# A change to a kernel

A Trainium2 kernel in raw Bass. Each change is traced through the code before it is run; then its result is given, and at the end why.

## The inputs

From the reference program:

~~~python
kernel_name = 'mk_conv_attn_hybrid_d2_conv_nchw256_r4_2a9b12'
~~~

The reference program's inputs, by name, type and shape:

~~~text
x: float32 [32, 64, 48, 48]
L0_conv_Wc: float32 [64, 64]
L0_conv_bc: float32 [64]
L1_attn_W_in: float32 [296, 64]
L1_attn_conv_w: float32 [160, 4]
L1_attn_conv_b: float32 [160]
L1_attn_dt_bias: float32 [8]
L1_attn_A_log: float32 [8]
L1_attn_Dp: float32 [8]
L1_attn_gnorm_w: float32 [128]
L1_attn_norm_w: float32 [64]
L1_attn_W_out: float32 [64, 128]
L1_ffn_gate_w: float32 [64, 8]
L1_ffn_gate_b: float32 [8]
L1_ffn_w1: float32 [8, 64, 256]
L1_ffn_b1: float32 [8, 256]
L1_ffn_w2: float32 [8, 256, 64]
L1_ffn_b2: float32 [8, 64]
~~~

## The kernel

This version passes the check below. Parts that the changes do not touch are left out, as marked.

~~~python
from contextlib import ExitStack
from math import gcd
import concourse.bass as bass
# ... lines 4 to 9 stand in the diff
ACT = mybir.ActivationFunctionType
AX = mybir.AxisListType.X
P = 128
C = 64
HEADS = 8
HD = 16
NS = 16
DI = HEADS * HD
XBC = DI + 2 * NS
ZX = XBC + DI + HEADS
E = 8
FF = 256
XF_SCALE = 256.0
PB = 384
PAD = 2
# ... lines 25 to 30 stand in the diff
    T = x.shape[2] * x.shape[3]
    TILES = T // P
    NPB = T // PB
    QP = TILES // 2
    UNITS = NPB * QP
# ... lines 36 to 41 left out
    with ExitStack() as ctx:
        def sb(name, shape, dt=F32):
# ... lines 44 to 50 left out
        ident = sb("ident", [P, P])
        tri_le = sb("tri_le", [P, P])
        tri_gt = sb("tri_gt", [P, P])
# ... lines 54 to 63 left out
        bc_b = sb("bc_b", [P, C])
        cb_b = sb("cb_b", [P, XBC])
        dtb_b = sb("dtb_b", [P, HEADS])
        nega_b = sb("nega_b", [P, HEADS])
        dp_b = sb("dp_b", [P, HEADS])
# ... lines 69 to 75 stand in the diff
        psum = ctx.enter_context(nc.psum_tensor("psum", [P, 8, 512], F32))
        filled = sem("filled")
        FILLS = E + 1
        def zeros(eng, d, r0, n):
            return eng.dma_start(d[bass.ds(r0, n), :].rearrange("(p r) c -> p (r c)", p=P).rearrange("p (r c) -> p r c", c=ZW),
# ... lines 81 to 84 left out
        with ExitStack() as c0:
# ... lines 86 to 96 left out
            c_pool = c0.enter_context(nc.semaphore("c_pool"))
# ... lines 98 to 100 left out
            with nc.Block() as block:
# ... lines 102 to 113 left out
                def _(sp):
                    sp.wait_ge(c_pool, 12)
                    with nc.allow_non_contiguous_dma(reason="small constants"):
                        for dst, src in loads:
                            sp.dma_start(dst, src).then_inc(c_load, 16)
                    sp.wait_ge(c_load, 16 * len(loads))
                @block.gpsimd
                def _(pool):
# ... lines 122 to 131 left out
                    pool.iota(eights[:, :], pattern=[[-1, E]], base=E, channel_multiplier=0,
                              allow_small_or_imprecise_dtypes=True).then_inc(c_pool, 1)
                    pool.wait_ge(c_pool, 12)
                    pool.affine_select(out=ident[:, :], in_=ident[:, :], compare_op=ALU.not_equal, fill=1.0, base=0,
                                       pattern=[[-1, P]], channel_multiplier=1).then_inc(c_pool, 1)
                    pool.affine_select(out=tri_le[:, :], in_=tri_le[:, :], compare_op=ALU.is_ge, fill=0.0, base=0,
                                       pattern=[[1, P]], channel_multiplier=-1).then_inc(c_pool, 1)
                    pool.affine_select(out=tri_gt[:, :], in_=tri_gt[:, :], compare_op=ALU.is_gt, fill=0.0, base=0,
                                       pattern=[[-1, P]], channel_multiplier=1).then_inc(c_pool, 1)
                    pv = pair[:, :].rearrange("p (g k) -> p g k", k=2)
                    pool.affine_select(out=pv, in_=pv, compare_op=ALU.not_equal, fill=0.5, base=0,
                                       pattern=[[-2, P // 2], [0, 2]], channel_multiplier=1).then_inc(c_pool, 1)
                    pool.wait_ge(c_pool, 16)
                    pool.affine_select(out=pv, in_=pv, compare_op=ALU.not_equal, fill=0.5, base=-1,
                                       pattern=[[-2, P // 2], [0, 2]], channel_multiplier=1).then_inc(c_pool, 1)
                @block.tensor
                def _(pe):
                    pe.wait_ge(c_load, 16 * len(loads))
                    pe.wait_ge(c_pool, 17)
                    pe.transpose(psum[0:C, 0, 0:C], wci[:, :], ident[0:C, 0:C])
                    for k, w in ((0, P), (1, P), (2, ZX - 2 * P)):
                        pe.transpose(psum[0:C, 1, k * P:k * P + w], win[0:w, k, :], ident[0:w, 0:w])
                    pe.transpose(psum[0:DI, 2, 0:C], wout[:, :], ident[0:C, 0:C]).then_inc(c_pe, 1)
                @block.scalar
                def _(act):
                    act.wait_ge(c_load, 16 * len(loads))
                    act.activation(al[:, :], al[:, :], ACT.Exp).then_inc(c_act, 1)
                    act.wait_ge(c_dve, 2)
                    w = nobody.shape[1]
                    act.dma_start(id_d.rearrange("(p r w) c -> p r (w c)", p=P, w=w),
                                  nobody[:, :].unsqueeze(1).to_broadcast([P, FB, w])).then_inc(filled, 16)
                    fill_rows(act, range(E // 2))
                @block.vector
                def _(dve):
# ... lines 166 to 172 left out
                    for h in (0, 1):
                        rows = slice(C * h, C * h + C)
# ... lines 175 to 177 left out
                    for h in (0, 1):
                        rows = slice(C * h, C * h + C)
# ... lines 180 to 185 left out
                    for h in (0, 1):
                        rows = slice(C * h, C * h + C)
                        dve.tensor_tensor(wa[rows, 0:XBC], wt[rows, 0:XBC], cwb[rows, :, 3 - h], ALU.mult)
                        dve.tensor_tensor(wb[rows, :], wt[rows, 0:XBC], cwb[rows, :, 1 - h], ALU.mult)
        with ExitStack() as c1:
            def sb1(name, shape, dt=F32):
                return c1.enter_context(nc.sbuf_tensor(name, shape, dt))
            names = []
            def sem1(name):
                s = c1.enter_context(nc.semaphore(name))
                names.append(s)
                return s
            xd = sb1("xd", [P, T])
            xf = sb1("xf", [P, T])
            st = [sb1(f"st{k}", [P, T], F16) for k in range(2)]
# ... lines 201 to 215 left out
            tmp = sb1("tmp", [P, T])
            x2 = sb1("x2", [P, T + 2 * PAD])
            gm = x2[:, 2 * PAD:2 * PAD + T].rearrange("p (t c) -> p t c", c=P)
# ... lines 219 to 221 left out
            dts = sb1("dts", [P, 6, TILES, HEADS])
            dec = sb1("dec", [P, 3, TILES, HEADS])
            xp = sb1("xp", [P, TILES, DI + HD])
            yi = sb1("yi", [P, TILES, DI])
            tok3 = yi[:, 0:TILES // 2, :].rearrange("p t (h c) -> p (t h) c", c=C)
            xn = yi[:, TILES // 2:TILES, :].rearrange("p t (h c) -> p (t h) c", c=C)
            GROUPS4 = [(g, min(4, TILES - g)) for g in range(0, TILES, 4)]
            NG4 = len(GROUPS4)
# ... lines 230 to 244 stand in the diff
            S = {n: sem1(n) for n in (
                "qk", "rel", "sq_act", "sq_dve", "av", "o_out",
# ... lines 247 to 261 stand in the diff
                    pool.memset(x2[:, 0:PAD + 1], 0.0)
                    pool.memset(xp[:, :, DI:DI + HD], 0.0)
                    for t in (states[:, :, :], b_t[:, :, :], c_t[:, :, :, :]):
                        pool.memset(t, 0.0)
                    pool.memset(tok3, 0.0)
                    pool.memset(slot_s[:, :], int(BIG))
# ... lines 268 to 273 stand in the diff
                    sp.dma_start(xd[C:P, :], x_d[0]).then_inc(x_in, 16)
                    sp.wait_ge(x_in, 32)
            def clear():
                ids = sorted(s.num for s in names)
                assert ids == list(range(ids[0], ids[0] + len(ids)))
                nc.all_engine_barrier()
                nc.sync.sem_clear(range(ids[0], ids[-1] + 1))
                nc.all_engine_barrier()
            clear()
            def bt(ap, n):
# ... lines 284 to 295 stand in the diff
            def plan(ssm, pre):
                prep = []
                if pre:
                    prep = [[("gn0", 0)], [("gn0", 1)], ["gn1"], ["gn2"], ["gn4"]] + [[("hh", k)] for k in range(4)]
                    h = len(prep)
# ... lines 301 to 309 left out
                seq = []
                if ssm:
                    ips = [("ip", k) for k in range(TILES)]
                    scat = [("scat", k) for k in range(TILES)]
                    for k in range(NG4 + 5):
# ... lines 315 to 324 left out
                        if 5 <= k:
                            g, n = GROUPS4[k - 5]
                            for t in range(g, g + n):
                                seq += [ips[t], scat[t]]
                    seq += ["sp1", "skip", ("bc", 0), ("bc", 1), "sp2", ("bc", 2), ("bc", 3), "sp3", ("bc", 4), ("xp", 0), ("xp", 1)]
                    for k in range(NG4):
# ... lines 331 to 338 stand in the diff
                        if k >= 1:
                            seq += [("in", k - 1)]
                    seq += ["yib"]
                    AFTER = [[], ["yz"], ["ysq"], ["ytr"], ["yvar"], ["op"], ["cen2"], ["sq2"], ["var2"], [], ["xl2"], [], ["tt"]]
# ... lines 343 to 346 left out
                    for c in range(TILES + 2):
                        if c < TILES:
                            seq += [("d", 2 * c)]
                        if c >= 2:
                            seq += [("yy", c - 2)]
# ... lines 352 to 359 stand in the diff
                        if c >= 1:
                            seq += next_prep()
                    for i in sorted(steps):
                        seq += steps[i]
                    seq += ["lg", "rk"]
                prep = sum(prep, [])
                seq += prep
                seq = [(x, 0) if isinstance(x, str) else x for x in seq]
                total = sum(WEIGHT[name] for name, _ in seq)
                at_unit = [[] for _ in range(UNITS)]
                turn = {}
                done = 0.0
# ... lines 372 to 386 left out
            def iteration(bi, par, conv, ssm, pre, nxt):
                at_unit, turn, on_dve = plan(ssm, pre)
# ... lines 389 to 393 left out
                me, ot = par, 1 - par
# ... lines 395 to 397 left out
                with nc.Block() as block:
                    @block.sync
                    def _(sp):
                        if conv and not ssm:
# ... lines 402 to 407 stand in the diff
                        if pre and nxt is not None:
                            sp.wait_ge(S["gt_done"], NG4)
                            sp.dma_start(xd[0:C, :], x_d[nxt]).then_inc(x_in, 16)
                            sp.dma_start(xd[C:P, :], x_d[nxt]).then_inc(x_in, 16)
                            sp.wait_ge(x_in, 32)
                        if ssm:
                            sp.wait_ge(t2_out, 32)
                    @block.gpsimd
                    def _(pool):
# ... lines 417 to 419 left out
                        def power(dst, src, ready, done, k=0):
                            pool.wait_ge(ready, k + 1)
                            pool.tensor_tensor(dst, src, half[:, 0:dst.shape[-1]], ALU.pow).then_inc(done, 1)
# ... lines 423 to 425 left out
                        def stage(name, k):
# ... lines 427 to 451 left out
                            elif name == "skip":
                                pool.wait_ge(scattered, bi * (32 * TILES))
                                pool.wait_ge(S["silu_done"], TILES)
                                pool.tensor_tensor(heads(yi[:, :, :]), xv,
                                                   dp_b[:, :].unsqueeze(1).unsqueeze(3).to_broadcast([P, TILES, HEADS, HD]),
                                                   ALU.mult).then_inc(S["skip_done"], 1)
                            elif name == "xp":
                                w = group(k)
# ... lines 460 to 473 stand in the diff
                                yf = yi[:, :, :].rearrange("p t c -> p (t c)")
                                pool.tensor_tensor(yf, yf, tmp[:, :], ALU.add).then_inc(S["yi_base"], 1)
                            elif name == "yz":
                                w = group(k)
                                pool.wait_ge(S["y_done"], w.stop)
# ... lines 479 to 492 left out
                    def _(pe):
# ... lines 494 to 513 left out
                        def mm(o, a, b, **kw):
                            return pe.matmul(o, a, b, start=True, stop=True, skip_group_check=True)
                        def stage(name, k):
# ... lines 517 to 547 left out
                            elif name == "ip":
# ... lines 549 to 552 left out
                                ins = pe.matmul(bank[:, 0:XBC], x2[:, o - 2:o - 2 + P], wb[:, :], start=False, stop=True,
                                                skip_group_check=True)
                            elif name == "bc":
                                g, n = GROUPS4[k]
                                pe.wait_ge(S["silu_done"], TILES)
                                for j in range(g, g + n):
                                    r, _ = tile_at(j)
                                    mm(bank[r:r + 2 * NS, 0:P], xbc[:, j, DI:XBC], ident[:, :])
                                    ins = mm(bank[r:r + NS, P:2 * P], xbc[:, j, DI + NS:XBC], ident[:, :])
                            elif name == "cum":
                                pe.wait_ge(S["a_done"], 1)
                                af = dts[:, 5].rearrange("p t h -> p (t h)")
# ... lines 565 to 570 stand in the diff
                                ins = mm(bank[:, 0:n * P], b_t[:, k, :], c_t[:, k, 0:n, :].rearrange("p t c -> p (t c)"))
                            elif name == "ds":
                                pe.wait_ge(S["xpp_done"], k + 1)
                                g, n = GROUPS4[k]
                                for j in range(g, g + n):
                                    ins = mm(bank[0:NS, (j - g) * P:(j - g + 1) * P], xbc[:, j, DI:DI + NS],
                                             tmp[:, j * P:(j + 1) * P])
                            elif name == "in":
                                g, n = GROUPS4[k]
                                if g + n - 1 >= 1:
                                    pe.wait_ge(S["state_done"], g + n - 1)
# ... lines 582 to 590 stand in the diff
                                    q, r = h % 4, h // 4
                                    ins = mm(bank[32 * q:32 * q + 32, r * P:(r + 1) * P], xp[:, k, HD * h:HD * h + 2 * HD],
                                             el[k % 2][:, h, :])
                            elif name == "yy":
                                pe.wait_ge(S["yts_done"], k + 1)
# ... lines 596 to 613 left out
                            elif name == "lg":
                                pe.wait_ge(S["t3t"], NG4)
# ... lines 616 to 625 left out
                            ins.then_inc(full[b], 1)
# ... lines 627 to 641 left out
                    def _(act):
# ... lines 643 to 655 left out
                        def bank(name, k):
                            ap, b, used = bank_of(name, k)
                            act.wait_ge(full[b], used + 1)
                            return ap, free[b]
                        def stage(name, k):
                            if name == "hh":
                                act.wait_ge(S["gn_ready"], 1)
                                rows, dst = ((slice(0, C), st[ot]), (slice(C, P), sw[ot]))[k % 2]
# ... lines 664 to 673 left out
                            elif name == "gx":
# ... lines 675 to 679 left out
                                act.activation(xd[:, g * P:(g + n) * P], ps[:, 0:n * P], ACT.Copy).then_inc(fr, 1)
# ... lines 681 to 685 left out
                            elif name == "xt":
                                g, n = PAIRS[k]
                                ps, _ = bank(name, k)
# ... lines 689 to 694 left out
                            elif name == "nrm":
# ... lines 696 to 698 left out
                                act.activation(gt[ot][:, g:g + n, :], gx[:, g:g + n, C:P], ACT.Square).then_inc(S["gsq_done"], 1)
# ... lines 700 to 704 left out
                            elif name == "sp1":
                                act.wait_ge(S["sp_in"], 1)
                                act.activation(dts[:, 2], dts[:, 1], ACT.Exp).then_inc(S["sp_exp"], 1)
                            elif name == "sp2":
                                act.wait_ge(S["sp_u"], 1)
                                act.activation(dts[:, 4], dts[:, 3], ACT.Ln).then_inc(S["sp_ln"], 1)
                            elif name == "bc":
                                r = 32 * GROUPS4[k][1]
                                ps, _ = bank(name, k)
                                act.activation(b_t[0:r, k, :], ps[0:r, 0:P], ACT.Copy).then_inc(S["bt_done"], 1)
                            elif name == "cum":
                                ps, fr = bank(name, k)
                                act.activation(dec[:, :, :, :].rearrange("p k t h -> p (k t h)"), ps[:, 0:3 * TILES * HEADS],
                                               ACT.Exp).then_inc(fr, 1)
# ... lines 719 to 724 stand in the diff
                                act.activation(el[c % 2][:, 4 * hf:4 * hf + 4, :].rearrange("p h t -> p (h t)"), ps, ACT.Exp)\
                                   .then_inc(fr, 1)
                                if hf:
                                    b, used = turn[name, k] % 3, turn[name, k] // 3
                                    act.wait_ge(free[b], used + 1)
                                    act.sem_inc(S["exp_done"], 1)
                            elif name == "yt":
                                if k >= 1:
                                    act.wait_ge(full[turn["yy", k - 1] % 3], turn["yy", k - 1] // 3 + 1)
                                ps, fr = bank(name, k)
                                act.activation(yts[:, :, :].rearrange("p r t -> p (r t)"), ps[:, 0:2 * P], ACT.Copy).then_inc(fr, 1)
                                b, used = turn[name, k] % 3, turn[name, k] // 3
                                act.wait_ge(free[b], used + 1)
                                act.sem_inc(S["yts_done"], 1)
# ... lines 739 to 743 left out
                            elif name == "ytr":
                                g, n = GROUPS4[k]
                                ps, fr = bank(name, k)
                                act.activation(yt_sb[:, g * P:(g + n) * P], ps[:, 0:n * P], ACT.Copy).then_inc(fr, 1)
# ... lines 748 to 755 left out
                            elif name == "tt":
                                g, n = PAIRS[k]
                                ps, fr = bank(name, k)
                                act.activation(tmp[:, (2 * g + n) * P:(2 * g + 2 * n) * P], ps[:, 0:n * P], ACT.Copy).then_inc(fr, 1)
# ... lines 760 to 762 left out
                            elif name == "lg":
                                act.wait_ge(S["sh_done"], 1)
                                act.activation(rt[:, 1], rt[:, 0], ACT.Exp).then_inc(S["pexp"], 1)
# ... lines 766 to 781 left out
                    def _(dve):
                        chain = [0]
                        def link(ins):
                            chain[0] += 1
                            ins.then_inc(dve_s, 1)
                            dve.wait_ge(dve_s, chain[0])
                        def bank(name, k):
                            ap, b, used = bank_of(name, k)
                            dve.wait_ge(full[b], used + 1)
                            return ap, free[b]
# ... lines 792 to 812 left out
                        def stage(name, k):
# ... lines 814 to 862 left out
                            elif name == "xl1":
# ... lines 864 to 869 left out
                                dve.tensor_tensor(xl[:, w, :], xl[:, w, :], bt(col[:, 4, w], C), ALU.mult).then_inc(S["xl_done"], 1)
                            elif name == "xn":
# ... lines 872 to 874 left out
                                dve.tensor_tensor(xn[:, w, :], xl[:, w, :], bt(col[:, 6, w], C), ALU.mult).then_inc(S["xn_done"], 1)
                            elif name == "xt":
# ... lines 877 to 884 left out
                                dve.engine_nop().then_inc(S["x2_d"], 1)
                                dve.engine_nop().then_inc(fr, 1)
                            elif name == "ip":
                                ps, _ = bank(name, k)
# ... lines 889 to 891 left out
                            elif name == "sp1":
                                dve.wait_ge(S["proj_d"], TILES)
                                link(dve.tensor_scalar(dts[:, 1], dts[:, 0], -1.0, None, ALU.mult))
                                dve.tensor_tensor(dts[:, 1], dts[:, 1], dts[:, 0], ALU.min).then_inc(S["sp_in"], 1)
                            elif name == "sp2":
                                dve.wait_ge(S["sp_exp"], 1)
                                dve.tensor_scalar(dts[:, 3], dts[:, 2], 1.0, None, ALU.add).then_inc(S["sp_u"], 1)
                                dve.wait_ge(S["sp_u"], 1)
                                link(dve.scalar_tensor_tensor(out=dts[:, 2], in0=dts[:, 3], scalar=-1.0, in1=dts[:, 2],
                                                              op0=ALU.add, op1=ALU.subtract))
                                link(dve.reciprocal(dts[:, 1], dts[:, 3]))
                                link(dve.tensor_tensor(dts[:, 2], dts[:, 2], dts[:, 1], ALU.mult))
                            elif name == "sp3":
                                dve.wait_ge(S["sp_ln"], 1)
# ... lines 906 to 913 stand in the diff
                                dve.wait_ge(S["xp_done"], k + 1)
                                dve.tensor_tensor(three(tmp, TILES)[:, w, :].rearrange("p t (h d) -> p t h d", h=HEADS),
                                                  xp[:, w, 0:DI].rearrange("p t (h d) -> p t h d", h=HEADS),
                                                  bt(dec[:, 1, w], HD), ALU.mult).then_inc(S["xpp_done"], 1)
                            elif name == "bc":
                                ps, fr = bank(name, k)
                                dve.wait_ge(S["bt_done"], k + 1)
# ... lines 921 to 924 left out
                                dve.engine_nop().then_inc(fr, 1)
                                dve.engine_nop().then_inc(S["ct_done"], 1)
                            elif name == "g":
                                g, n = GROUPS4[k]
                                ps, fr = bank(name, k)
                                dve.tensor_tensor(gm[:, g:g + n, :], three(ps, n), mid(tri_le[:, :], n, P), ALU.mult).then_inc(fr, 1)
                                dve.wait_ge(fr, turn[name, k] // 3 + 1)
                            elif name == "st":
                                g, n = GROUPS4[k]
                                ps, fr = bank("ds", k)
                                if k == 0:
                                    dve.wait_ge(S["dec_done"], 1)
                                for j in range(g, min(g + n, TILES - 1)):
# ... lines 938 to 944 left out
                                    dve.tensor_tensor(states[r1:r1 + NS, s1, :], ps[0:NS, (j - g) * P:(j - g + 1) * P],
                                                      sdec[r:r + NS, :], ALU.add).then_inc(S["state_done"], 1)
                                dve.wait_ge(S["state_done"], min(g + n, TILES - 1))
                                dve.engine_nop().then_inc(fr, 1)
                            elif name == "in":
                                g, n = GROUPS4[k]
                                ps, fr = bank(name, k)
                                link(dve.tensor_tensor(
                                    tmp[:, g * P:(g + n) * P].rearrange("p (t h d) -> p (t h) d", t=n, h=HEADS),
                                    ps[:, 0:n * P].rearrange("p (t h d) -> p (t h) d", t=n, h=HEADS),
                                    bt(dec[:, 0, g:g + n, :].rearrange("p t h -> p (t h)"), HD), ALU.mult))
                                dve.engine_nop().then_inc(fr, 1)
                                dve.engine_nop().then_inc(S["inter_d"], 1)
                            elif name == "m":
                                dve.wait_ge(S["exp_done"], k + 1)
                                e_ = el[k % 2]
                                dve.tensor_tensor(e_[:, :, :], e_[:, :, :], mid(gm[:, k, :], HEADS, P), ALU.mult)\
                                   .then_inc(S["m_done"], 1)
                            elif name == "yy":
                                if k == 0:
                                    dve.wait_ge(S["yi_base"], 1)
                                ps, fr = bank(name, k)
                                yv = yi[:, k, :].rearrange("p (h d) -> p h d", h=HEADS)
                                dve.tensor_tensor(yv, yv, ps[:, 0:2 * P].rearrange("p (h d) -> p h d", d=32)[:, :, 0:HD], ALU.add)\
                                   .then_inc(S["y_done"], 1)
                                dve.wait_ge(S["y_done"], k + 1)
                                dve.engine_nop().then_inc(fr, 1)
                            elif name == "yvar":
# ... lines 973 to 975 left out
                                dve.tensor_scalar(col[:, 1, w], col[:, 1, w], 1.0 / DI, 1e-5, ALU.mult, ALU.add).then_inc(S["yvar"], 1)
                            elif name == "op":
                                if k == 0:
                                    dve.wait_ge(S["res_done"], NG4)
# ... lines 980 to 984 left out
                                dve.wait_ge(fr, turn[name, k] // 3 + 1)
                                dve.tensor_tensor(tok2[:, w, :], tok2[:, w, :], res[:, w, :], ALU.add).then_inc(S["t2_done"], 1)
# ... lines 987 to 993 left out
                            elif name == "xl2":
                                w = group(k)
                                dve.wait_ge(S["pow2"], k + 1)
                                dve.tensor_tensor(tok3[:, w, :], tok3[:, w, :], bt(col[:, 4, w], C), ALU.mult).then_inc(S["t3_done"], 1)
                            elif name == "lg":
                                ps, fr = bank(name, k)
                                link(dve.tensor_tensor(rt[:, 0], three(ps, TILES, E), mid(gb_b[:, :], TILES, E), ALU.add))
                                dve.engine_nop().then_inc(fr, 1)
                                link(dve.tensor_reduce(col[:, 2, :], rt[:, 0], AX, ALU.max))
                                link(dve.tensor_tensor(rt[:, 0], rt[:, 0], bt(col[:, 2, :], E), ALU.subtract))
                                dve.engine_nop().then_inc(S["sh_done"], 1)
# ... lines 1005 to 1056 left out
            with nc.Block() as block:
                @block.gpsimd
                def _(pool):
                    scatter(pool, range(TILES))
                    pool.wait_ge(scattered, (B + 1) * 32 * TILES)
            nc.all_engine_barrier()
        with ExitStack() as c2:
# ... lines 1064 to 1071 left out
            HT = NT // 2
# ... lines 1073 to 1081 left out
            xt = sb2("xt", [P, 2, HT * P])
# ... lines 1083 to 1106 left out
            def rows(sp, e, s):
                sp.dma_start(xin[:, s % 3], buf_d[bass.ds(e * STRIDE + s * FBLK, FBLK), :]
                             .rearrange("(p t) c -> p t c", p=P)).then_inc(e_x[s % 3], 16)
            with nc.Block() as block:
                @block.vector
                def _(dve):
                    dve.memset(w1s[:, :, :], 0.0)
                    dve.memset(yo[:, :, :, :], 0.0)
                    dve.memset(who_all[:, 0:LAG, :], int(BIG))
                @block.sync
                def _(sp):
                    sp.dma_start(b2_b[:, :, :], b2.partition_broadcast(P)).then_inc(e_w, 16)
                    sp.dma_start(who_all[:, LAG:LAG + E * FB, :], id_d.rearrange("(s p t) c -> p s (t c)", p=P, t=NT))\
                      .then_inc(e_w, 16)
                    for h in (0, 1):
                        sp.dma_start(w1_all[C * h:C * h + C, :, :], w1.rearrange("e c f -> c e f")).then_inc(e_w, 16)
                        sp.dma_start(w2_all[:, :, h, :], w2[:, h * P:(h + 1) * P, :].rearrange("e f c -> f e c")).then_inc(e_w, 16)
                    for s in range(AHEAD):
                        rows(sp, 0, s)
                    sp.wait_ge(e_w, 16 * 6)
                    for s in range(AHEAD):
                        sp.wait_ge(e_x[s], 16)
# ... lines 1129 to 1131 left out
            with nc.Fori(0, E) as e:
                with nc.Block() as block:
                    @block.sync
                    def _(sp):
                        for s in range(AHEAD, FB):
                            sp.wait_ge(e_xt, s - 2)
                            rows(sp, e, s)
                        for k in range(AHEAD):
                            last = max(range(k, FB, 3))
                            sp.wait_ge(e_xt, last + 1)
                            rows(sp, (e + 1) % E, k)
                        for k in range(AHEAD):
                            sp.wait_ge(e_x[k], 16 * len(range(k, FB, 3)))
                    @block.gpsimd
                    def _(pool):
                        pool.tensor_copy(who[:, :, :], who_all[:, bass.ds(e * FB, FB), :]).then_inc(e_who, 1)
                        pool.wait_ge(e_who, 1)
                        for i in range(FB):
                            if i >= LAG:
                                pool.wait_ge(e_yo, 2 * (i - LAG + 1))
                            scatter_rows(pool, i)
                        for k in range(YB):
                            if EY[k]:
                                pool.wait_ge(e_y[k], e * EY[k] + EY[k])
                    @block.tensor
                    def _(pe):
# ... lines 1158 to 1209 left out
                    def _(act):
# ... lines 1211 to 1235 left out
                    def _(dve):
# ... lines 1237 to 1263 left out
            with nc.Block() as block:
                @block.gpsimd
                def _(pool):
                    pool.tensor_copy(who[:, 0:LAG, :], who_all[:, E * FB:E * FB + LAG, :]).then_inc(e_who, 1)
                    pool.wait_ge(e_who, 1)
                    for i in range(LAG):
                        scatter_rows(pool, i)
                    for k in range(YB):
                        if SCAT[:LAG].count(k):
                            pool.wait_ge(e_y[k], E * EY[k] + 16 * NT * SCAT[:LAG].count(k))
            clear2()
        with ExitStack() as c3:
# ... lines 1276 to 1288 left out
            of = sb3("of", [P, 2, TILES // 2, P])
# ... lines 1290 to 1298 left out
            with nc.Block() as block:
                @block.vector
                def _(dve):
                    for k, v in enumerate((1e4, -1e4, 0.0)):
                        dve.memset(subst[:, k, :], v)
            clear3()
            with nc.Fori(0, B // NB) as it:
                with nc.Block() as block:
                    @block.gpsimd
                    def _(pool):
                        def times_gain(n):
                            y = yg[:, n % R]
                            pool.wait_ge(g_t[n % R], 32 * (n // R + 1))
                            gv = gain[:, bass.ds(it * (NB * TILES) + n * TILES, TILES)]
                            pool.tensor_tensor(y, y, bt(gv, C), ALU.mult).then_inc(g_mul, 1)
                        times_gain(0)
                        for n in range(NB):
                            if n + 1 < NB:
                                times_gain(n + 1)
                            pool.wait_ge(g_fix, n + 1)
                            pool.tensor_tensor(t2[:, n % R], t2[:, n % R], yg[:, n % R], ALU.add).then_inc(g_sum, 1)
                    @block.sync
                    def _(sp):
                        for n in range(NB):
                            if n >= R:
                                sp.wait_ge(g_tr, n - R + 1)
                            for dst, src in ((yg, y_d), (t2, t2_d)):
                                sp.dma_start(dst[:, n % R], src[bass.ds(it * (NB * T) + n * T, T), :]
                                             .rearrange("(t p) c -> p t c", p=P)).then_inc(g_t[n % R], 16)
                    @block.scalar
                    def _(act):
                        for n in range(NB):
                            act.wait_ge(g_tr, n + 1)
                            if n >= 2:
                                act.wait_ge(g_o[n % 2], 32 * (n // 2))
                            b0 = 3 * (n % 2)
                            flat = psum[:, b0:b0 + 3, :].rearrange("p b n -> p (b n)")
                            act.activation(of[:, n % 2].rearrange("p j t -> p (j t)"), flat[:, 0:TILES * C], ACT.Copy)\
                               .then_inc(g_of, 1)
                            act.wait_ge(g_of, n + 1)
                            od = out_d[bass.ds(it * NB + n, 1), :, :].rearrange("b c (j h t) -> (b c) j h t", h=2, t=P)
                            for h in (0, 1):
                                act.dma_start(od[:, :, h, :], of[C * h:C * h + C, n % 2]).then_inc(g_o[n % 2], 16)
                        for k in (0, 1):
                            if k < NB:
                                act.wait_ge(g_o[k], 32 * len(range(k, NB, 2)))
                    @block.tensor
                    def _(pe):
                        for n in range(NB):
                            pe.wait_ge(g_sum, n + 1)
                            if n >= 2:
                                pe.wait_ge(g_of, n - 1)
                            for j in range(TILES // 2):
                                ins = pe.transpose(psum[:, 3 * (n % 2) + j // 4, (j % 4) * P:(j % 4 + 1) * P],
                                                   t2[:, n % R, 2 * j:2 * j + 2, :].rearrange("p t c -> p (t c)"), ident[:, :])
                            ins.then_inc(g_tr, 1)
                    @block.vector
                    def _(dve):
                        chain = [0]
                        def link(ins):
                            chain[0] += 1
                            ins.then_inc(g_ch, 1)
                            dve.wait_ge(g_ch, chain[0])
                        for n in range(NB):
                            y = yg[:, n % R]
                            dve.wait_ge(g_mul, n + 1)
                            if n >= 1:
                                dve.wait_ge(g_fix, n)
                            for op, limit, to in ((ALU.is_gt, FLT_MAX, 0), (ALU.is_lt, -FLT_MAX, 1)):
                                link(dve.tensor_scalar(msk[:, :, :], y, limit, None, op))
                                link(dve.copy_predicated(y, msk[:, :, :], subst[:, to:to + 1, :].to_broadcast([P, TILES, C])))
                            link(dve.tensor_tensor(msk[:, :, :], y, y, ALU.not_equal))
                            dve.copy_predicated(y, msk[:, :, :], subst[:, 2:3, :].to_broadcast([P, TILES, C])).then_inc(g_fix, 1)
# ... lines 1372 to 1375 left out
def kernel(**inputs):
# ... lines 1377 to 1386 left out
    shape = inputs['x'].shape
# ... lines 1388 to 1391 left out
~~~

## The check

Each version is built for the chip and then run in the instruction-level simulator with its race detector on. The run must end, and the outputs must be finite and agree with the reference within bounds. A version can fail by a data race, a semaphore race, a deadlock, NaN or inf, wrong values, a read of memory that it has not written, or a refusal by the build. The simulator fills memory that was never written with NaN and refuses most reads of bytes that still belong to an earlier tile.

## Change 1, to the kernel above

~~~diff
--- before.py
+++ after.py
@@ -4,6 +4,7 @@
 from concourse import mybir
 F32 = mybir.dt.float32
 F16 = mybir.dt.float16
+BF16 = mybir.dt.bfloat16
 I32 = mybir.dt.int32
 U32 = mybir.dt.uint32
 ALU = mybir.AluOpType
@@ -25,6 +26,9 @@
 BIG = 1.0e6
 FBLK = 768
 FLT_MAX = 3.4028234663852886e38
+PIECES = 3
+LOG_FLUSH = -104.0
+LATE = -16384.0
 def build(nc, x, Wc, bc, W_in, conv_w, conv_b, dt_bias, A_log, Dp, gnorm_w, norm_w, W_out,
           gate_w, gate_b, w1, b1, w2, b2, out):
     B = x.shape[0]
@@ -69,7 +73,7 @@
         gb_b = sb("gb_b", [P, E])
         b1_c = sb("b1_c", [P, E, 2])
         carry = sb("carry", [P, E])
-        ZW = gcd(PB, T * C // P)
+        ZW = gcd(PB // 2, T * C // P)
         zero = sb("zero", [P, ZW])
         nobody = sb("nobody", [P, E * FBLK // P], I32)
         gain = sb("gain", [P, B * TILES])
@@ -230,15 +234,30 @@
             b_t = sb1("b_t", [P, NG4, P])
             c_t = sb1("c_t", [P, NG4, 4, P])
             states = sb1("states", [P, NG4, P])
-            sdec = sb1("sdec", [P, P])
-            at = [sb1(f"at{k}", [P, HEADS, P]) for k in range(2)]
+            LANES = -(-TILES // 4)
+            LANE_GROUPS = [(g, min(4, LANES - g)) for g in range(0, LANES, 4)]
+            dl = sb1("dl", [P, LANES, P], BF16)
+            dr = sb1("dr", [P, LANES, HEADS, P], BF16)
+            row = sb1("row", [P, 3], I32)
+            rowf = sb1("rowf", [P, 6])
+            head = sb1("head", [P, HEADS])
+            delta = sb1("delta", [P, HEADS])
+            late = sb1("late", [P, P], BF16)
+            ident_h = sb1("ident_h", [P, P], BF16)
             el = [sb1(f"el{k}", [P, HEADS, P]) for k in range(2)]
+            arep = tmp[:, 0:TILES * 4 * HEADS]
+            cr = el[0][:, 0:4, :].rearrange("p h t -> p (h t)")
+            cb = el[1][:, 0:2, :].rearrange("p h t -> p (h t)").bitcast(BF16)
             yts = sb1("yts", [P, 2, P])
-            rt = sb1("rt", [P, 5, TILES, E])
+            sdec = yts[:, 0, :]
+            assert 5 * TILES * E <= HEADS * P
+            rt = el[0][:, :, :].rearrange("p h t -> p (h t)")[:, 0:5 * TILES * E].rearrange("p (k t e) -> p k t e", k=5, e=E)
             slot_s = sb1("slot_s", [P, TILES], I32)
             id_s = sb1("id_s", [P, TILES], I32)
             token = sb1("token", [P, TILES])
             scattered = c1.enter_context(nc.semaphore("scattered"))
+            r_pool = sem1("r_pool")
+            dr_in = sem1("dr_in")
             x_in = sem1("x_in")
             t2_out = sem1("t2_out")
             dve_s = sem1("dve_s")
@@ -247,15 +266,17 @@
                 "gn_mean", "gn_var2", "gn_ve", "gn_rs", "gn_ready", "hh_done", "xf_done",
                 "split_done", "gsq_done", "rn2_done", "gt_sum", "gt_done",
                 "xl_done", "res_done", "cen1", "sq1", "var1", "pow1", "rv1", "powr", "xn_done", "x2_a", "x2_d", "proj_d", "silu_done",
-                "skip_done", "sp_in", "sp_exp", "sp_u", "sp_ln", "a_done", "dec_done", "xp_done", "xpp_done", "bt_done", "ct_done",
+                "skip_done", "sp_in", "sp_exp", "sp_u", "sp_ln", "a_done", "dec_done", "ar_done", "cb_done", "dl_done", "xp_done", "xpp_done", "bt_done", "ct_done",
                 "state_done", "inter_d", "yi_base",
-                "at_done", "exp_done", "m_done", "yts_done", "y_done",
+                "exp_done", "m_done", "yts_done", "y_done",
                 "yz_done", "ysq_done", "yvar", "ypow", "yt_out", "t2_done", "cen2", "sq2", "var2", "pow2", "t3_done",
                 "t3t", "sh_done", "pexp", "oh_done")}
             full = [sem1(f"bank_full{k}") for k in range(3)]
             free = [sem1(f"bank_free{k}") for k in range(3)]
             def tile_at(j):
                 return 32 * (j % 4), j // 4
+            def bt_(ap, n):
+                return ap.unsqueeze(len(ap.shape)).to_broadcast(list(ap.shape) + [n])
             with nc.Block() as block:
                 @block.gpsimd
                 def _(pool):
@@ -268,6 +289,31 @@
                     pool.memset(id_s[:, :], 0)
                     pool.iota(token[:, :], pattern=[[P, TILES]], base=0, channel_multiplier=1,
                               allow_small_or_imprecise_dtypes=True)
+                    pool.iota(row[:, 0:1], pattern=[[0, 1]], base=0, channel_multiplier=1).then_inc(r_pool, 1)
+                    pool.iota(head[:, :], pattern=[[1, HEADS]], base=0, channel_multiplier=0,
+                              allow_small_or_imprecise_dtypes=True).then_inc(r_pool, 1)
+                @block.vector
+                def _(dve):
+                    done = [0]
+                    def link(ins):
+                        done[0] += 1
+                        ins.then_inc(dve_s, 1)
+                        dve.wait_ge(dve_s, done[0])
+                    dve.wait_ge(r_pool, 2)
+                    link(dve.tensor_scalar(row[:, 1:2], row[:, 0:1], 3, 3, ALU.logical_shift_right, ALU.bitwise_and))
+                    link(dve.tensor_scalar(row[:, 2:3], row[:, 0:1], HEADS - 1, None, ALU.bitwise_and))
+                    link(dve.tensor_copy(rowf[:, 0:2], row[:, 1:3]))
+                    link(dve.tensor_scalar(rowf[:, 4:5], rowf[:, 0:1], float(PIECES), None, ALU.is_lt))
+                    link(dve.tensor_scalar(rowf[:, 5:6], rowf[:, 0:1], float(PIECES), None, ALU.is_ge))
+                    link(dve.tensor_scalar(rowf[:, 2:3], rowf[:, 0:1], 1.0, -1.0, ALU.is_ge, ALU.mult))
+                    link(dve.tensor_scalar(rowf[:, 3:4], rowf[:, 0:1], 2.0, -1.0, ALU.is_ge, ALU.mult))
+                    link(dve.tensor_scalar(delta[:, :], head[:, :], rowf[:, 1:2], None, ALU.is_equal))
+                    link(dve.tensor_scalar(delta[:, :], delta[:, :], rowf[:, 4:5], -1.0, ALU.mult, ALU.mult))
+                    for k in range(LANES):
+                        dve.tensor_copy(dr[:, k, :, :], bt_(delta[:, :], P))
+                    dve.memset(dl[:, :, :], 0.0)
+                    dve.tensor_copy(ident_h[:, :], ident[:, :])
+                    dve.tensor_scalar(late[:, :], tri_le[:, :], 1.0, -LATE, ALU.subtract, ALU.mult)
                 @block.sync
                 def _(sp):
                     sp.dma_start(xd[0:C, :], x_d[0]).then_inc(x_in, 16)
@@ -284,12 +330,12 @@
                 return ap.unsqueeze(len(ap.shape)).to_broadcast(list(ap.shape) + [n])
             def mid(ap, n, w):
                 return ap.unsqueeze(1).to_broadcast([P, n, w])
-            BANKED = {"ot", "xt", "ip", "bc", "cum", "g", "ds", "in", "d", "yt", "yy", "ytr", "op", "tt", "lg", "rk",
+            BANKED = {"ot", "xt", "ip", "bc", "cum", "cl", "g", "ds", "in", "d", "yt", "yy", "ytr", "op", "tt", "lg", "rk",
                       "gn1", "gn2", "xtr", "gx"}
             XG = [(g, min(8, TILES - g)) for g in range(0, TILES, 8)]
             PAIRS = [(g // 2, n // 2) for g, n in GROUPS4]
             WEIGHT = dict(ot=1.3, sq1=0.1, var1=0.6, xl1=0.8, xn=0.3, xt=0.6, ip=0.1, scat=0, skip=0, sp1=0.8, sp2=2.362, sp3=0.8,
-                          bc=0.5, xp=0, cum=0.85, xpp=0, g=0.2, at=0, ds=0.2, st=1.3, yib=0, d=0.15, yt=0.15, yy=0.1, m=0.09,
+                          bc=0.5, xp=0, cum=0.85, cl=0.4, xpp=0, g=0.2, ds=0.2, st=1.3, yib=0, d=0.15, yt=0.15, yy=0.1, m=0.09,
                           gn1=0.3, gn2=0.09, gn4=0.312, hh=0.3, split=0, xtr=0.1, gx=0.2, nrm=0.128, val=0, yz=0, ysq=0.1, ytr=0.1,
                           yvar=0.4, op=0.5, cen2=0.7, sq2=0.1, var2=1.05, xl2=0.3, tt=0.2, lg=3, rk=5, gn0=2)
             WEIGHT["in"] = 0.3
@@ -331,8 +377,10 @@
                         seq += [("g", k)] + next_prep()
                         if k == 0:
                             seq += ["cum"]
+                        if k < len(LANE_GROUPS):
+                            seq += [("cl", k)]
                         seq += [("xp", k + 2)] * (k + 2 < NG4) + [("xpp", k - 1)] * (k > 0)
-                    seq += [("xpp", NG4 - 1), ("at", 0), ("at", 1)]
+                    seq += [("xpp", NG4 - 1)]
                     for k in range(NG4 + 1):
                         if k < NG4:
                             seq += [("ds", k), ("st", k)] + next_prep()
@@ -352,8 +400,6 @@
                         if c < TILES:
                             seq += [("d", 2 * c + 1), ("m", c)]
                         seq += steps.pop(2 * c, [])
-                        if c + 2 < TILES:
-                            seq += [("at", c + 2)]
                         if 1 <= c < TILES + 1:
                             seq += [("yt", c - 1)]
                         seq += steps.pop(2 * c + 1, [])
@@ -402,6 +448,11 @@
                             fill_rows(sp, range(E // 2, E))
                         if ssm:
                             zeros(sp, y_d, (bi - 1) * T, T).then_inc(t2_out, 16)
+                            sp.wait_ge(S["dl_done"], len(LANE_GROUPS))
+                            for c in range(TILES):
+                                of, k = 32 * (c % 4), c // 4
+                                sp.dma_start(dr[of + PIECES * HEADS:of + PIECES * HEADS + PIECES, k, :, :],
+                                             dl[of:of + PIECES * HEADS, k, :]).then_inc(dr_in, 16)
                             sp.wait_ge(S["t2_done"], NG4)
                             sp.dma_start(t2_d[bass.ds((bi - 1) * T, T), :].rearrange("(t p) c -> p t c", p=P),
                                          tok2[:, :, :]).then_inc(t2_out, 16)
@@ -460,14 +511,6 @@
                                 pool.wait_ge(S["a_done"], 1)
                                 pool.tensor_tensor(heads(xp[:, w, 0:DI]), xv[:, w], bt(dts[:, 4, w], HD), ALU.mult)\
                                     .then_inc(S["xp_done"], 1)
-                            elif name == "at":
-                                if k < 2:
-                                    pool.wait_ge(S["a_done"], 1)
-                                else:
-                                    t = turn["d", 2 * k - 3]
-                                    pool.wait_ge(full[t % 3], t // 3 + 1)
-                                pool.tensor_tensor(at[k % 2][:, :, :], mid(tri_le[:, :], HEADS, P), bt(dts[:, 5, k, :], P), ALU.mult)\
-                                    .then_inc(S["at_done"], 1)
                             elif name == "yib":
                                 pool.wait_ge(S["inter_d"], NG4)
                                 pool.wait_ge(S["skip_done"], 1)
@@ -565,6 +608,13 @@
                                 w = TILES * HEADS
                                 for n, m in enumerate((tri_le, tri_gt, ones)):
                                     ins = mm(bank[:, n * w:(n + 1) * w], m[:, :], af)
+                            elif name == "cl":
+                                pe.wait_ge(S["ar_done"], 1)
+                                g, n = LANE_GROUPS[k]
+                                for j in range(g, g + n):
+                                    w = min(4, TILES - 4 * j)
+                                    ins = mm(bank[0:32 * w, (j - g) * P:(j - g + 1) * P],
+                                             arep[:, 32 * 4 * j:32 * (4 * j + w)], tri_le[:, :])
                             elif name == "g":
                                 pe.wait_ge(S["ct_done"], k + 1)
                                 n = GROUPS4[k][1]
@@ -582,9 +632,14 @@
                                 for j in range(g, g + n):
                                     ins = mm(bank[:, (j - g) * P:(j - g + 1) * P], c_t[:, k, j - g, :], states[:, k, :])
                             elif name == "d":
-                                pe.wait_ge(S["at_done"], k // 2 + 1)
-                                atf = at[k // 2 % 2][:, :, :].rearrange("p h t -> p (h t)")
-                                ins = mm(bank, tri_gt[:, :], atf[:, 512 * (k % 2):512 * (k % 2) + 512])
+                                if k == 0:
+                                    pe.wait_ge(dr_in, 16 * TILES)
+                                c, hf = divmod(k, 2)
+                                rows, j = slice(32 * (c % 4), 32 * (c % 4) + 32), c // 4
+                                pe.matmul(bank, ident_h[:, :], mid(late[:, :], 4, P), start=True, stop=False, skip_group_check=True)
+                                ins = pe.matmul(bank, dl[rows, j, :],
+                                                dr[rows, j, 4 * hf:4 * hf + 4, :].rearrange("p h t -> p (h t)"),
+                                                start=False, stop=True, skip_group_check=True)
                             elif name == "yt":
                                 pe.wait_ge(S["m_done"], k + 1)
                                 for h in range(HEADS):
@@ -719,6 +774,13 @@
                                 b, used = turn[name, k] % 3, turn[name, k] // 3
                                 act.wait_ge(free[b], used + 1)
                                 act.sem_inc(S["dec_done"], 1)
+                            elif name == "cl":
+                                ps, _ = bank(name, k)
+                                if k >= 1:
+                                    act.wait_ge(S["dl_done"], k)
+                                g, n = LANE_GROUPS[k]
+                                rows = slice(0, 32 * min(4, TILES - 4 * g))
+                                act.activation(cb[rows, 0:n * P], ps[rows, 0:n * P], ACT.Copy).then_inc(S["cb_done"], 1)
                             elif name == "d":
                                 c, hf = divmod(k, 2)
                                 ps, fr = bank(name, k)
@@ -906,8 +968,24 @@
                                 link(dve.tensor_tensor(dts[:, 4], dts[:, 4], dts[:, 2], ALU.subtract))
                                 link(dve.scalar_tensor_tensor(out=dts[:, 4], in0=dts[:, 0], scalar=0.0, in1=dts[:, 4],
                                                               op0=ALU.max, op1=ALU.add))
-                                dve.tensor_tensor(dts[:, 5], dts[:, 4], mid(nega_b[:, :], TILES, HEADS), ALU.mult)\
-                                   .then_inc(S["a_done"], 1)
+                                link(dve.tensor_tensor(dts[:, 5], dts[:, 4], mid(nega_b[:, :], TILES, HEADS), ALU.mult))
+                                link(dve.tensor_scalar(dts[:, 5], dts[:, 5], LOG_FLUSH, None, ALU.max))
+                                dve.engine_nop().then_inc(S["a_done"], 1)
+                                dve.tensor_copy(arep.rearrange("p (t r h) -> p t r h", r=4, h=HEADS),
+                                                dts[:, 5].unsqueeze(2).to_broadcast([P, TILES, 4, HEADS])).then_inc(S["ar_done"], 1)
+                            elif name == "cl":
+                                ps, fr = bank(name, k)
+                                dve.wait_ge(S["cb_done"], k + 1)
+                                g, n = LANE_GROUPS[k]
+                                rows, w = slice(0, 32 * min(4, TILES - 4 * g)), slice(0, n * P)
+                                link(dve.scalar_tensor_tensor(out=cr[rows, w], in0=cb[rows, w], scalar=rowf[rows, 2:3], in1=ps[rows, w],
+                                                              op0=ALU.mult, op1=ALU.add))
+                                dve.engine_nop().then_inc(fr, 1)
+                                link(dve.tensor_copy(cb[rows, w], cr[rows, w]))
+                                link(dve.scalar_tensor_tensor(out=cr[rows, w], in0=cb[rows, w], scalar=rowf[rows, 3:4], in1=cr[rows, w],
+                                                              op0=ALU.mult, op1=ALU.add))
+                                dve.tensor_scalar(dl[rows, g:g + n, :].rearrange("p k t -> p (k t)"), cr[rows, w], rowf[rows, 4:5],
+                                                  rowf[rows, 5:6], ALU.mult, ALU.add).then_inc(S["dl_done"], 1)
                             elif name == "xpp":
                                 w = group(k)
                                 dve.wait_ge(S["dec_done"], 1)
~~~

### Trace

1. The hunks in order.
- Constants: BF16, PIECES=3, LOG_FLUSH=-104, LATE=-16384.
- `ZW` becomes `gcd(PB // 2, T * C // P)`, which resizes `zero`.
- Buffers: `at` and the separate `sdec` and `rt` go. `dl`, `dr`, `row`, `rowf`, `head`, `delta`, `late` and `ident_h` come. Aliases are `arep` (tmp), `cr` (el[0]), `cb` (el[1]), `sdec` (yts) and `rt` (el[0]). Semaphores `r_pool` and `dr_in` come.
- S: `ar_done`, `cb_done`, `dl_done` replace `at_done`. Helper `bt_`.
- Setup: two Pool iotas and a new vector block.
- Plan: banked stage `cl`; `at` is removed.
- SP: 18 SBUF-to-SBUF DMAs into `dr`.
- Pool `at` removed; PE `cl` added and `d` rewritten; ACT `cl`; DVE `sp3` tail and `cl`.

2. Sizes. `seq` names ("bc", 0) to ("bc", 4), so NG4=5 and TILES is 17 to 20. T divisible by 384 and an even TILES give TILES=18, T=2304, LANES=5, LANE_GROUPS=[(0,4),(4,1)]. The assert is 5·18·8=720 <= 1024. Space per partition: added 1280+10240+12+24+32+32+256+256=12132 bytes. Removed: `at` 8192, `sdec` 512, `rt` 2880, and `zero` falls from 384 to 192 floats (768), in all 12352. The sum shrinks by 220, and small padding does not upset it. 1152/192=6 whole chunks, and any width divisible by 384 is divisible by 192.

3. Setup block. DVE waits `r_pool` 2, which needs both iotas. Each dependent op is wrapped in `link`. For row p: r=(p>>3)&3, h=p&7. rowf 2..5 are -(r>=1), -(r>=2), r<3, r>=3. `delta` is -1 at the row's own head when r<3, else 0. `dr` is filled from it, `dl` is zeroed, `ident_h` copies `ident`, and `late` is (tri_le-1)·16384. The unlinked tail ops do not depend on each other. The barriers in `clear()` stand before any reader, and `dve_s` and `r_pool` are in `names`, so both are cleared. The new semaphores are made in the same consecutive run. Closed.

4. Who else uses `tmp` while `arep` lives there? `arep` is columns 0..575, written in sp3 and signalled by `ar_done`. PE reads 0..511 in cl 0 (j=0..3, w=4) and 512..575 in cl 1 (j=4, w=2). The next printed writer is xpp 0 on DVE, placed after cl 1 in `seq`. DVE's cl 1 first waits `full`, which PE's last cl matmul increments, so the write after read is ordered. Earlier `tmp` users, perhaps in the norm or prep stages, are left out; no printed line conflicts.

5. `cl` arithmetic. lhsT row (t, r, h) times tri_le (1 where token <= time) gives the running sum C. Lane group 0 writes rows 0:128, columns 0:512; group 1 writes rows 0:64, columns 0:128, and ACT and DVE take exactly those rows. ACT writes bf16(C) to `cb`; DVE forms C minus it for r>=1, rounds again, and subtracts again for r>=2. `dl` then holds three bf16 pieces in rows r=0,1,2 and ones in r=3. Three pieces carry about fp32 precision.

6. `cl` ordering. ACT reads PSUM first, then DVE after `cb_done` k+1, so the two engines never share the bank. DVE alone increments `fr`, once, after a linked read. ACT's second write of `cb` waits `dl_done` 1. Could cl 1 overwrite `cr` while cl 0's last op reads it? That last op increments `dl_done`, ACT waits on it before `cb_done` 2, and DVE waits `cb_done` 2 first. Ordered.

7. SP DMAs. For c=0 the source is dl[0:24, 0, :] and the destination dr[24:27, 0, :, :]; for c=17, dl[32:56, 4, :] goes to dr[56:59, 4, :, :]. Elements are 24·128=3·8·128. Row r·8+h lands at row 24+r, head h, as wanted. The partition step stays in dim 0 on each side, so the Trainium skill's warning about a later dim stepping partitions does not apply. Does the unequal shape matter? The skill's account of engine counts takes each side's slowest dim separately, so dims may differ; here 3 engines serve. The builder's shape test is not printed. PE waits 16·18=288, the total of all the DMAs, so shared counting hides no unfinished one. SP waits `dl_done` 2, the number of lane groups, and nothing before that in SP depends on `d`. No cycle.

8. PE `d`. The first bf16 matmul, ident_h by `late` broadcast over four heads, puts 0 or -16384 over all 512 columns with start=True. The second has K=32 at partition 0, 32, 64 or 96, positions the Trainium skill permits, and adds to the same bank with start=False. The sum over rows is -C_s from the three pieces plus C_t from rows 24..26; rows 27..31 of `dr` remain zero from setup. So s<=t gives C_t-C_s, the old value. For s>t, the clamp bounds |C| by 128·104=13312, so the exponent is at most -3072 and exp gives 0; no inf meets the mask's zero. The clamp itself only affects factors already below the fp32 range. The 3-D moving operand against a flat 512 output has equal counts and a zero step on a read; whether the builder compares shapes is not printed.

9. Is the pair of matmuls in one bank unsafe? The first covers the whole array and the second one row tile. They start and complete in program order by the TensorE page, and a later stage on the same bank first waits `free`. The row-tile warning concerns two differing tiles of one tiling mode in one bank; here each `d` stage has a full-height matmul and one tile. Closed.

10. Removed `at_done`. It ordered only Pool's `at` against PE. The `el` hazard is separate: `d` 2c follows yt c-2 in PE order, so ACT's write after `full` of `d` is safe. `cr` and `cb` are finished before `el` is written, because PE `d` 0 waits `dr_in`, which follows `dl_done` 2.

11. `sdec` and `rt`. The last `st` read of yts[:, 0] precedes DVE's m 0, which PE yt 0 waits for, and ACT writes yts only after that. `rt` is first written at `lg` after its `full`, behind all PE yt reads of el[0]. Uses in the omitted rk lines are unseen.

12. Operands: the bitwise ops work on int32, both pointer scalars of one op are fp32, and each `scalar_tensor_tensor` has at most one PSUM input. Every stage in `seq` has a WEIGHT entry, `cl` included.

13. Weighing. No fault follows from the printed lines. The riskiest new access is the partition-reshaping DMA into `dr`, closed by `pe.wait_ge(dr_in, 16 * TILES)` behind `dl_done`. What stays open is a builder shape test on that DMA or on the broadcast matmul operand, and an unseen user of `tmp`. The forecast is a pass.

Verdict before the run: it passes the check (chance of passing: 77 in 100).

### Result

The version passed the check. It also gave the right result on a Trainium2 chip.

## Why change 1 passed

A near version was refused by the build:

~~~text
AssertionError: ran out of SBUF while allocating tensor slot_s (dt.int32[128, 18]); need 72B, have 64B (base=229280, top=229344)
  line 1458, in kernel: build(nc, *args)
  line 251, in build: slot_s = sb1("slot_s", [P, TILES], I32)
  line 195, in sb1: return c1.enter_context(nc.sbuf_tensor(name, shape, dt))
~~~

From that version to this one (the hunks that bear on the fault; 8 others are left out):

~~~diff
--- before.py
+++ after.py
@@ -73,5 +74,5 @@
         b1_c = sb("b1_c", [P, E, 2])
         carry = sb("carry", [P, E])
-        ZW = gcd(PB, T * C // P)
+        ZW = gcd(PB // 2, T * C // P)
         zero = sb("zero", [P, ZW])
         nobody = sb("nobody", [P, E * FBLK // P], I32)
@@ -234,5 +235,4 @@
             c_t = sb1("c_t", [P, NG4, 4, P])
             states = sb1("states", [P, NG4, P])
-            sdec = sb1("sdec", [P, P])
             LANES = -(-TILES // 4)
             LANE_GROUPS = [(g, min(4, LANES - g)) for g in range(0, LANES, 4)]
@@ -243,8 +243,12 @@
             head = sb1("head", [P, HEADS])
             delta = sb1("delta", [P, HEADS])
+            late = sb1("late", [P, P], BF16)
+            ident_h = sb1("ident_h", [P, P], BF16)
             el = [sb1(f"el{k}", [P, HEADS, P]) for k in range(2)]
+            arep = tmp[:, 0:TILES * 4 * HEADS]
             cr = el[0][:, 0:4, :].rearrange("p h t -> p (h t)")
             cb = el[1][:, 0:2, :].rearrange("p h t -> p (h t)").bitcast(BF16)
             yts = sb1("yts", [P, 2, P])
+            sdec = yts[:, 0, :]
             assert 5 * TILES * E <= HEADS * P
             rt = el[0][:, :, :].rearrange("p h t -> p (h t)")[:, 0:5 * TILES * E].rearrange("p (k t e) -> p k t e", k=5, e=E)
~~~

SBUF space is where this change could most easily have broken. Per partition it adds 1280 (`dl`) + 10240 (`dr`) + 100 (`row`, `rowf`, `head`, `delta`) + 512 (`late`, `ident_h`) = 12132 bytes. It drops 8192 (`at`), 512 (`sdec`), 2880 (`rt`) and 768 from `zero`, 12352 in all, so it needs 220 fewer than the kernel before it.

The near version kept `gcd(PB, T * C // P)` = 384 floats and a separate `sdec`, and had no `late` or `ident_h`. Its net was +548. The message shows 64 bytes left at `slot_s`; it and the printed `id_s` and `token` take 72 each, 216, so that version was at least 152 short.

`ZW = gcd(PB // 2, T * C // P)` gives 192 floats and frees 768 bytes. `sdec = yts[:, 0, :]` frees the 512 that `late` and `ident_h` use. By these sums 64 + 768 - 216 = 616 bytes remain, less small padding. `arep` takes none, being a view of `tmp`.

The rule, that allocations must not run past the top, comes from the message. Its top, 229344, is an address and not a size, so it does not contradict the about 208 KiB that the Trainium skill's SBUF page calls usable, which is 224 KiB (229376 bytes) active less the 16 KiB DMA scratch.

The trace in hindsight. The forecast was right. Step 2 decided it: 12132 bytes added against 12352 removed recounts exactly, so a kernel that fitted before still fits; the message's `dt.int32[128, 18]` confirms TILES=18. Step 13 ranked the DMA into `dr` as riskiest, whereas the near version broke on space, which step 2 had closed. The result settles the builder doubts of steps 7 and 8: the DMA with 24 source and 3 destination partitions, and the broadcast moving operand, were accepted. Step 4 (other users of `tmp`) and step 11 (the `rk` lines) rested on left-out lines; the passes on simulator and chip show no conflict there.

To carry over. When a change adds SBUF buffers to a nearly full kernel, add up in bytes every buffer added, dropped, shrunk or turned into a view, and compare the net with the version that fitted.
